# A change to a kernel

A Trainium2 kernel in raw Bass. Each change is traced through the code before it is run; then its result is given, and at the end why.

## The inputs

From the reference program:

~~~python
kernel_name = 'mk_conv_seq_d2_conv_nchw64_685f7f'
~~~

The reference program's inputs, by name, type and shape:

~~~text
x: float32 [32, 64, 56, 56]
L0_conv_W2: float32 [8, 8, 36]
L0_conv_b2: float32 [64]
L0_conv_W3: float32 [8, 8, 120]
L0_conv_b3: float32 [64]
L0_conv_beta2: float32 [1, 64, 1, 1]
L0_conv_beta3: float32 [1, 64, 1, 1]
L1_conv_w_inside: float32 [64, 64, 1, 1]
L1_conv_gamma1: float32 [64]
L1_conv_beta1: float32 [64]
L1_conv_mean1: float32 [64]
L1_conv_var1: float32 [64]
L1_conv_w_dw: float32 [64, 1, 3, 3]
L1_conv_gamma2: float32 [64]
L1_conv_beta2: float32 [64]
L1_conv_mean2: float32 [64]
L1_conv_var2: float32 [64]
~~~

## The kernel

This version passes the check below.

~~~python
from contextlib import ExitStack
import numpy as np
import concourse.bass as bass
import concourse.mybir as mybir
F32 = mybir.dt.float32
F32R = mybir.dt.float32r
ALU = mybir.AluOpType
ACT = mybir.ActivationFunctionType
AX = mybir.AxisListType
C, H, W = 64, 56, 56
HW = H * W
G, CPG = 8, 8
EPS = 1e-5
NCH = 7
LAG_T, LAG_U, LAG_R, LAG_Y = 2, 2, 4, 4
CH = HW // NCH
NT = 25
KEYS = [128] * 24 + [64]
MAIN = 3072
PIECE = MAIN // 2
BUDGET = 4400
BETWEEN = 500
REM = HW - MAIN
GROUPS = [range(a, b) for a, b in ((0, 4), (4, 8), (8, 12), (12, 16), (16, 19), (19, 22), (22, 25))]
BATCHES = [range(0, 7), range(7, 13), range(13, 19), range(19, 25)]
RING = 10
QC = 392
HALF = 1536
def group_of(t):
    return next(g for g, r in enumerate(GROUPS) if t in r)
def batch_of(t):
    return next(b for b, r in enumerate(BATCHES) if t in r)
class Fill:
    def __init__(self, kind, n, i, j, step):
        self.kind, self.n, self.i, self.j, self.step = kind, n, i, j, step
        if kind in "gr":
            self.ops = [(t, 0) for t in BATCHES[i]]
            self.cost = 115 if kind == "g" else 35
        elif kind == "o":
            self.ops = [(t, h) for t in GROUPS[i] for h in range(2)]
            self.cost = 348
        else:
            self.ops = [(t, q) for t in GROUPS[i] for q in range(4)]
            self.cost = 179
def plan(n_img, budget, between):
    pre = []
    for n in range(n_img):
        for b, r in enumerate(BATCHES):
            pre.append(Fill("r", n, b, 0, NT * n + r[0] - 3))
            pre.append(Fill("g", n, b, 0, -3 if n == 0 else NT * (n - 1) + 10 + 3 * b))
    pre.sort(key=lambda f: f.step)
    main = []
    for n in range(n_img):
        for g, r in enumerate(GROUPS):
            step = NT * n + r[-1] + 3
            main += [Fill("o", n, g, p, step) for p in range(4)]
            main += [Fill("z", n, g, i, step) for i in range(2)]
    steps, fills, ended = {}, [], {}
    s, cur, at = -3, None, 0
    while pre or main or cur:
        left, todo = budget, ([], [])
        while left > 0 or s < 0:
            if cur is None:
                if pre and pre[0].step <= s:
                    cur = pre.pop(0)
                elif main and main[0].step <= s:
                    cur = main.pop(0)
                else:
                    break
                fills.append(cur)
                at = 0
            part = int(left <= budget - between)
            todo[part].append((len(fills) - 1, at))
            left -= cur.cost
            at += 1
            if at == len(cur.ops):
                ended[len(fills) - 1] = s + 0.5 * part
                cur = None
        steps[s] = todo
        s += 1
    return steps, fills, ended, s
def build(nc, a, out, n_img):
    x = a["x"].rearrange("n c h w -> n c (h w)")
    yd = nc.dram_tensor("yd", (n_img, C, HW), F32, kind="Internal").ap()
    hld = nc.dram_tensor("hld", (n_img, 2, 32, HW), F32, kind="Internal").ap()
    layer0(nc, a, x, yd, hld, n_img)
    attention(nc, a, yd, hld, out.rearrange("n c h w -> n c (h w)"), n_img)
def layer0(nc, a, x, yd, hld, n_img):
    ctx = ExitStack()
    with ctx:
        def sb(name, shape, dt=F32):
            return ctx.enter_context(nc.sbuf_tensor("l0_" + name, shape, dt))
        def sem(name):
            return ctx.enter_context(nc.semaphore("l0_" + name))
        X2 = [sb(f"X2{i}", [128, HW]) for i in range(2)]
        X4 = [sb(f"X4{i}", [128, HW]) for i in range(2)]
        YO = [sb(f"YO{i}", [128, HW]) for i in range(2)]
        HO = sb("HO", [64, HW], F32R)
        LO = sb("LO", [64, HW], F32R)
        XX = [sb(f"XX{i}", [128, CH], F32R) for i in range(4)]
        XB = [sb(f"XB{i}", [128, CH]) for i in range(8)]
        P2 = [sb(f"P2{i}", [128, CH]) for i in range(4)]
        U = [sb(f"U{i}", [128, CH]) for i in range(4)]
        self_ = sb("self", [128, 8, 128])
        sel = sb("sel", [128, 8, 128], F32R)
        R = sb("R", [128, 32])
        alpha = sb("alpha", [128, 1])
        W3 = sb("W3", [128, 4, 128])
        W2 = sb("W2", [128, 4, 128])
        be3 = sb("be3", [128, 4, 128])
        be2 = sb("be2", [128, 4, 128])
        bias = sb("bias", [128, 4])
        bt = sb("bt", [128, 3])
        A = [ctx.enter_context(nc.psum_tensor(f"l0_A{i}", [128, 512], F32)) for i in range(3)]
        B = [ctx.enter_context(nc.psum_tensor(f"l0_B{i}", [128, 512], F32)) for i in range(2)]
        T = [ctx.enter_context(nc.psum_tensor(f"l0_T{i}", [128, 512], F32)) for i in range(2)]
        Y = ctx.enter_context(nc.psum_tensor("l0_Y", [128, 512], F32))
        s_c = sem("c")
        s_ld = [sem(f"ld{i}") for i in range(2)]
        s_st = [sem(f"st{i}") for i in range(2)]
        s_ms = sem("ms")
        v_w = sem("vw")
        v_wt = sem("vwt")
        p_ab = sem("pab")
        p_t = sem("pt")
        p_r = sem("pr")
        a_xb = sem("axb")
        a_h = sem("ah")
        a_hy = sem("ahy")
        g_l = sem("gl")
        g_ly = sem("gly")
        v_p2 = sem("vp2")
        v_u = sem("vu")
        v_y = sem("vy")
        NU = NCH * n_img
        NQ = 4 * NU
        def loaded(eng, n):
            eng.wait_ge(s_ld[n % 2], 96 * (n // 2 + 1))
        def stored(eng, n):
            eng.wait_ge(s_st[n % 2], 128 * (n // 2 + 1))
        def cols(u):
            return slice((u % NCH) * CH, (u % NCH + 1) * CH)
        block = ctx.enter_context(nc.Block())
        @block.sync
        def _(e):
            for dst, src in ((self_[:, :, :], a["sel"]), (W3[:, :, :], a["W3"]), (W2[:, :, :], a["W2"]),
                             (R[:, :], a["R"]), (alpha[:, :], a["alpha"]), (bias[:, :], a["bias"]),
                             (be3[:, :, :].rearrange("p m c -> p (m c)"), a["be3"].partition_broadcast(128)),
                             (be2[:, :, :].rearrange("p m c -> p (m c)"), a["be2"].partition_broadcast(128))):
                e.dma_start(dst, src).then_inc(s_c, 16)
            def load(n):
                b = n % 2
                if n >= 2:
                    e.wait_ge(g_l, NCH * (n - 1))
                    e.wait_ge(v_y, NCH * (n - 1))
                else:
                    e.wait_ge(s_ms, 2)
                for h in range(2):
                    e.dma_start(X2[b][64 * h:64 * h + 64, :], x[n]).then_inc(s_ld[b], 16)
                for m in range(4):
                    e.dma_start(X4[b][32 * m:32 * m + 16, :], x[n, 16 * m:16 * m + 16]).then_inc(s_ld[b], 16)
            load(0)
            if n_img > 1:
                load(1)
            for n in range(n_img):
                e.wait_ge(v_y, NCH * (n + 1))
                for m in range(4):
                    e.dma_start(yd[n, 16 * m:16 * m + 16], YO[n % 2][32 * m:32 * m + 16, :])\
                     .then_inc(s_st[n % 2], 16)
                if n + 2 < n_img:
                    load(n + 2)
                e.wait_ge(a_hy, NCH * (n + 1))
                e.wait_ge(g_ly, NCH * (n + 1))
                for part, t in enumerate((HO, LO)):
                    for m in range(2):
                        e.dma_start(hld[n, part, 16 * m:16 * m + 16], t[32 * m:32 * m + 16, :].bitcast(F32))\
                         .then_inc(s_st[n % 2], 16)
            for n in range(max(0, n_img - 2), n_img):
                stored(e, n)
        def low_y(e, u):
            n = u // NCH
            e.wait_ge(a_hy, u + 1)
            if u % NCH == 0 and n >= 1:
                stored(e, n - 1)
            e.tensor_tensor(LO[:, cols(u)], YO[n % 2][0:64, cols(u)], HO[:, cols(u)].bitcast(F32),
                            ALU.subtract).then_inc(g_ly, 1)
        @block.gpsimd
        def _(e):
            for i in range(2):
                e.memset(X4[i][:, :], 0.0).then_inc(s_ms, 1)
            def low_x(u):
                e.wait_ge(a_h, u + 1)
                e.tensor_tensor(XX[u % 4][64:128, :], X2[(u // NCH) % 2][64:128, cols(u)],
                                XX[u % 4][64:128, :].bitcast(F32), ALU.subtract).then_inc(g_l, 1)
            low_x(0)
            low_x(1)
            for u in range(NU):
                if u + 2 < NU:
                    low_x(u + 2)
                if u >= 1:
                    low_y(e, u - 1)
            low_y(e, NU - 1)
        @block.scalar
        def _(e):
            def high_x(u):
                if u % NCH == 0:
                    loaded(e, u // NCH)
                if u >= 4:
                    e.wait_ge(p_ab, 4 * (u - 3))
                e.activation(XX[u % 4][:, :], X2[(u // NCH) % 2][:, cols(u)], ACT.Copy).then_inc(a_h, 1)
            def high_y(u):
                n = u // NCH
                e.wait_ge(v_y, u + 1)
                if u % NCH == 0 and n >= 1:
                    stored(e, n - 1)
                e.activation(HO[:, cols(u)], YO[n % 2][0:64, cols(u)], ACT.Copy).then_inc(a_hy, 1)
            high_x(0)
            high_x(1)
            for q in range(NQ):
                u = q // 4
                e.wait_ge(p_ab, q + 1)
                if q >= 8:
                    e.wait_ge(v_u, q - 7)
                e.activation(XB[q % 8][:, :], B[q % 2][:, 0:CH], ACT.Copy).then_inc(a_xb, 1)
                if q % 4 == 1 and u + 2 < NU:
                    high_x(u + 2)
                if q % 4 == 3 and u >= 2:
                    high_y(u - 2)
            for u in range(max(0, NU - 2), NU):
                high_y(u)
        @block.vector
        def _(e):
            k = [0]
            def link(ins):
                ins.then_inc(v_w, 1)
                k[0] += 1
                e.wait_ge(v_w, k[0])
            e.wait_ge(s_c, 16 * 8)
            link(e.tensor_copy(sel[:, :, :], self_[:, :, :]))
            link(e.tensor_tensor(W3[:, :, :], W3[:, :, :], be3[:, :, :], ALU.mult))
            link(e.tensor_scalar(W3[:, :, :], W3[:, :, :], 0.1, None, ALU.mult))
            link(e.tensor_tensor(W2[:, :, :], W2[:, :, :], be2[:, :, :], ALU.mult))
            link(e.tensor_tensor(W3[:, :, :], W3[:, :, :], W2[:, :, :], ALU.add))
            link(e.tensor_tensor(bt[:, 0:1], bias[:, 2:3], bias[:, 3:4], ALU.mult))
            link(e.tensor_scalar(bt[:, 1:2], bt[:, 0:1], 0.1, None, ALU.mult))
            link(e.tensor_tensor(bt[:, 2:3], bias[:, 0:1], bias[:, 1:2], ALU.mult))
            link(e.tensor_tensor(bt[:, 0:1], bt[:, 1:2], bt[:, 2:3], ALU.add))
            e.tensor_copy(bt[:, 1:2], bt[:, 0:1]).then_inc(v_wt, 1)
            e.wait_ge(v_wt, 1)
            def pairs(q):
                e.wait_ge(a_xb, q + 1)
                if q >= 4:
                    e.wait_ge(p_t, q - 3)
                e.scalar_tensor_tensor(out=P2[q % 4][:, :], in0=A[q % 3][:, 0:CH], scalar=alpha[:, 0:1],
                                       in1=XB[q % 8][:, :], op0=ALU.add, op1=ALU.mult).then_inc(v_p2, 1)
            def outer(q):
                e.wait_ge(p_t, q + 1)
                if q >= 4:
                    e.wait_ge(p_r, q - 3)
                e.tensor_tensor(U[q % 4][:, :], T[q % 2][:, 0:CH], XB[q % 8][:, :], ALU.mult).then_inc(v_u, 1)
            def close(u):
                n = u // NCH
                e.wait_ge(p_r, 4 * u + 4)
                if u % NCH == 0:
                    loaded(e, n)
                    if n >= 2:
                        stored(e, n - 2)
                        e.wait_ge(a_hy, NCH * (n - 1))
                        e.wait_ge(g_ly, NCH * (n - 1))
                e.scalar_tensor_tensor(out=YO[n % 2][:, cols(u)], in0=Y[:, 0:CH], scalar=bt[:, 0:1],
                                       in1=X4[n % 2][:, cols(u)], op0=ALU.add, op1=ALU.add).then_inc(v_y, 1)
            for i in range(NQ + LAG_Y):
                if i < NQ:
                    pairs(i)
                if 0 <= i - LAG_U < NQ:
                    outer(i - LAG_U)
                u, m = divmod(i - LAG_Y, 4)
                if m == 3 and 0 <= u < NU:
                    close(u)
        @block.tensor
        def _(e):
            for i in range(NQ + LAG_R):
                if i < NQ:
                    q, u, m = i, i // 4, i % 4
                    if q == 0:
                        e.wait_ge(v_wt, 1)
                    if m == 0:
                        e.wait_ge(g_l, u + 1)
                    if q >= 3:
                        e.wait_ge(v_p2, q - 2)
                    e.matmul(A[q % 3][:, 0:CH], sel[:, m, :], XX[u % 4][:, :], start=True, stop=True)
                    if q >= 2:
                        e.wait_ge(a_xb, q - 1)
                    e.matmul(B[q % 2][:, 0:CH], sel[:, 4 + m, :], XX[u % 4][:, :], start=True, stop=True)\
                     .then_inc(p_ab, 1)
                q = i - LAG_T
                if 0 <= q < NQ:
                    e.wait_ge(v_p2, q + 1)
                    if q >= 2:
                        e.wait_ge(v_u, q - 1)
                    e.matmul(T[q % 2][:, 0:CH], W3[:, q % 4, :], P2[q % 4][:, :], start=True, stop=True)\
                     .then_inc(p_t, 1)
                q = i - LAG_R
                if 0 <= q < NQ:
                    u, m = q // 4, q % 4
                    e.wait_ge(v_u, q + 1)
                    if m == 0 and u >= 1:
                        e.wait_ge(v_y, u)
                    e.matmul(Y[32 * m:32 * m + 32, 0:CH], R[:, :], U[q % 4][:, :], start=True, stop=True)\
                     .then_inc(p_r, 1)
def attention(nc, a, yd, hld, out, n_img):
    steps, fills, ended, s_end = plan(n_img, BUDGET, BETWEEN)
    total = NT * n_img
    index = {(f.kind, f.n, f.i, f.j): k for k, f in enumerate(fills)}
    ends = {}
    for k, s in ended.items():
        ends.setdefault(s, []).append(k)
    for n in range(n_img):
        for b, r in enumerate(BATCHES):
            assert ended[index["r", n, b, 0]] < NT * n + r[0]
            assert ended[index["g", n, b, 0]] < NT * n + 1
    for s in range(RING, total):
        n, t = divmod(s - RING, NT)
        assert ended[index["z", n, group_of(t), 1]] <= s
    ctx = ExitStack()
    with ctx:
        def sb(name, shape, dt=F32):
            return ctx.enter_context(nc.sbuf_tensor("at_" + name, shape, dt))
        def sem(name):
            return ctx.enter_context(nc.semaphore("at_" + name))
        ring = sb("ring", [128, RING, HW])
        THM = [sb(f"THM{i}", [128, HW], F32R) for i in range(2)]
        THS = sb("THS", [128, HW], F32R)
        YT = [sb(f"YT{i}", [65, 896]) for i in range(2)]
        GT = [sb(f"GT{i}", [128, NT, C]) for i in range(2)]
        SREM = sb("SREM", [128, 2, 7, REM])
        ACC = sb("ACC", [128, 4, QC])
        ZACC = sb("ZACC", [128, 2, QC])
        OUTB = sb("OUTB", [128, HW // 2])
        CIN = sb("CIN", [128, 30, 58])
        ZB = sb("ZB", [128, 30, 56])
        TMP = sb("TMP", [128, HW // 2])
        ZC = sb("ZC", [98, 32])
        MX = sb("MX", [128, 2 * NT, 3])
        NM = sb("NM", [128, 4])
        ZS = sb("ZS", [128, 4, 3])
        ZT = sb("ZT", [128, 4])
        RZ = sb("RZ", [128, 4])
        ones = sb("ones", [128, 32])
        WG = sb("WG", [65, C])
        bn1 = sb("bn1", [65, 5, C])
        bn2 = sb("bn2", [128, 5])
        bq = sb("bq", [128, 5])
        w9 = sb("w9", [128, 9])
        PS = ctx.enter_context(nc.psum_tensor("at_S", [128, MAIN], F32))
        AV = [ctx.enter_context(nc.psum_tensor(f"at_AV{i}", [128, 512], F32)) for i in range(2)]
        att = nc.dram_tensor("att", (2, C, HW), F32, kind="Internal").ap()
        zd = nc.dram_tensor("zd", (2, HW), F32, kind="Internal").ap()
        rzd = nc.dram_tensor("rzd", (2, HW), F32, kind="Internal").ap()
        s_c = sem("c")
        s_thm = [sem(f"thm{i}") for i in range(2)]
        s_ths = [sem(f"ths{i}") for i in range(2)]
        s_yt = [sem(f"yt{i}") for i in range(2)]
        s_acc = sem("acc")
        s_zc = sem("zc")
        s_rz = sem("rz")
        s_ep = sem("ep")
        s_out = sem("out")
        g_ms = sem("gms")
        g_w = sem("gw")
        g_done = sem("gdone")
        a_sq = sem("asq")
        v_w = sem("vw")
        v_wt = sem("vwt")
        v_ms = sem("vms")
        v_nm = sem("vnm")
        v_r = sem("vr")
        v_ev = sem("vev")
        v_rc = sem("vrc")
        pe_s = sem("pes")
        pe_f = sem("pef")
        a_p1 = sem("ap1")
        a_p2 = sem("ap2")
        block = ctx.enter_context(nc.Block())
        def ready_at(n):
            return ended[index["z", n, len(GROUPS) - 1, 1]]
        @block.sync
        def _(e):
            for dst, src in ((bn1[:, 0:4, :].rearrange("p a c -> p (a c)"), a["bn1"].partition_broadcast(65)),
                             (bn1[0:64, 4, :], a["wg"]), (bn2[:, 0:4], a["bn2"]), (w9[:, :], a["w9"])):
                e.dma_start(dst, src).then_inc(s_c, 16)
            e.wait_ge(g_ms, 3)
            def thm(n):
                if n >= 2:
                    e.wait_ge(pe_s, 2 * NT * (n - 1))
                for blk in range(4):
                    e.dma_start(THM[n % 2][32 * blk:32 * blk + 32, :].bitcast(F32), hld[n, blk % 2]).then_inc(s_thm[n % 2], 16)
            def ths(n, h):
                lo, hi = (0, HALF) if h == 0 else (HALF, HW)
                if n >= 1:
                    e.wait_ge(pe_s, 2 * (NT * (n - 1) + (12 if h == 0 else NT)))
                for blk in range(4):
                    e.dma_start(THS[32 * blk:32 * blk + 32, lo:hi].bitcast(F32), hld[n, blk // 2, :, lo:hi])\
                     .then_inc(s_ths[h], 16)
            def yt(n, b):
                k = 4 * n + b
                if k >= 2:
                    e.wait_ge(pe_f, index["g", (k - 2) // 4, (k - 2) % 4, 0] + 1)
                r = BATCHES[b]
                lo, hi = 128 * r[0], min(128 * (r[-1] + 1), HW)
                e.dma_start(YT[k % 2][0:64, 0:hi - lo], yd[n, :, lo:hi]).then_inc(s_yt[k % 2], 16)
            def acc_out(n, kind, i):
                e.wait_ge(v_ev, index[kind, n, len(GROUPS) - 1, i] + 1)
                if kind == "o":
                    for h in range(2):
                        q = 2 * i + h
                        e.dma_start(att[n % 2, :, QC * q:QC * q + QC], ACC[64 * h:64 * h + 64, i, :])\
                         .then_inc(s_acc, 16)
                else:
                    for j in range(4):
                        q = 4 * i + j
                        e.dma_start(zd[n % 2, QC * q:QC * q + QC].rearrange("(o q) -> o q", o=1),
                                    ZACC[32 * j:32 * j + 1, i, :]).then_inc(s_acc, 16)
            def z_in(n):
                e.wait_ge(s_acc, 256 * (n + 1))
                e.dma_start(ZC[:, :], zd[n % 2].rearrange("(p f) -> p f", f=32)).then_inc(s_zc, 16)
            def z_out(n):
                e.wait_ge(v_rc, n + 1)
                e.dma_start(rzd[n % 2].rearrange("(p f) -> p f", f=32), ZC[:, :]).then_inc(s_rz, 16)
                e.wait_ge(s_rz, 16 * (n + 1))
                if n >= 1:
                    e.wait_ge(g_done, n)
                    e.wait_ge(s_out, 32 * n)
                for h in range(2):
                    p = slice(64 * h, 64 * h + 64)
                    r0, r1, d0 = (0, 29, 1) if h == 0 else (27, 56, 0)
                    e.dma_start(ZB[p, d0:d0 + 29, :].rearrange("p r w -> p (r w)"),
                                rzd[n % 2, W * r0:W * r1].partition_broadcast(64)).then_inc(s_ep, 16)
                    e.dma_start(CIN[p, d0:d0 + 29, 1:57],
                                att[n % 2, :, W * r0:W * r1].rearrange("c (r w) -> c r w", w=W)).then_inc(s_ep, 16)
                    e.dma_start(OUTB[p, :], yd[n, :, HW // 2 * h:HW // 2 * (h + 1)]).then_inc(s_ep, 16)
            def store(n):
                e.wait_ge(g_done, n + 1)
                for h in range(2):
                    e.dma_start(out[n, :, HW // 2 * h:HW // 2 * (h + 1)], OUTB[64 * h:64 * h + 64, :])\
                     .then_inc(s_out, 16)
            todo = []
            for n in range(n_img):
                f = NT * n
                todo.append((f - NT + 0.2 if n >= 1 else -9, thm, (n,)))
                todo.append((f - NT + 13 if n >= 1 else -8, ths, (n, 0)))
                todo.append((f + 0.1 if n >= 1 else -7, ths, (n, 1)))
                for b in range(4):
                    k = index["g", n, b, 0]
                    todo.append((ended[k] - 5 + 0.01 * b if n >= 1 else -6 + 0.1 * b, yt, (n, b)))
                for kind, m in (("o", 4), ("z", 2)):
                    for i in range(m):
                        todo.append((ended[index[kind, n, len(GROUPS) - 1, i]] + 1, acc_out, (n, kind, i)))
                r = ready_at(n)
                todo.append((r + 1.5, z_in, (n,)))
                todo.append((r + 4, z_out, (n,)))
                todo.append((r + 15, store, (n,)))
            for _, f, args in sorted(todo, key=lambda v: v[0]):
                f(*args)
            e.wait_ge(s_out, 32 * n_img)
        @block.gpsimd
        def _(e):
            for t in (ones,):
                e.memset(t[:, :], 1.0).then_inc(g_ms, 1)
            e.memset(CIN[:, :, :], 0.0).then_inc(g_ms, 1)
            e.memset(ZB[:, :, :], 0.0).then_inc(g_ms, 1)
            k = [0]
            def link(ins):
                ins.then_inc(g_w, 1)
                k[0] += 1
                e.wait_ge(g_w, k[0])
            O3 = OUTB[:, :].rearrange("p (r w) -> p r w", w=W)
            T3 = TMP[:, :].rearrange("p (r w) -> p r w", w=W)
            e.wait_ge(v_wt, 1)
            for n in range(n_img):
                e.wait_ge(s_ep, 96 * (n + 1))
                link(e.tensor_tensor(CIN[:, :, 1:57], CIN[:, :, 1:57], ZB[:, :, :], ALU.mult))
                link(e.tensor_scalar(OUTB[:, :], OUTB[:, :], 1.0, bq[:, 4:5], ALU.mult, ALU.add))
                for i in range(3):
                    for j in range(3):
                        v = 3 * i + j
                        link(e.tensor_scalar(T3, CIN[:, i:i + 28, j:j + 56], w9[:, v:v + 1], 0.0,
                                             ALU.mult, ALU.add))
                        if v < 8:
                            link(e.tensor_tensor(O3, O3, T3, ALU.add))
                        else:
                            e.tensor_tensor(O3, O3, T3, ALU.add).then_inc(g_done, 1)
        @block.scalar
        def _(e):
            e.wait_ge(v_w, 2)
            e.activation(bn1[:, 3, :], bn1[:, 3, :], ACT.Sqrt).then_inc(a_sq, 1)
            e.activation(bn2[:, 3:4], bn2[:, 3:4], ACT.Sqrt).then_inc(a_sq, 1)
            def first(s):
                n, t = divmod(s, NT)
                k, i = KEYS[t], s % 4
                e.wait_ge(v_nm, s + 1)
                if s >= RING:
                    m, u = divmod(s - RING, NT)
                    e.wait_ge(pe_f, index["z", m, group_of(u), 1] + 1)
                b = batch_of(t)
                dst = ring[0:k, s % RING, :]
                for c, (lo, hi, src) in enumerate(((0, PIECE, PS[0:k, 0:PIECE]), (PIECE, MAIN, PS[0:k, PIECE:MAIN]),
                                                   (MAIN, HW, SREM[0:k, b % 2, t - BATCHES[b][0], :]))):
                    e.activation(dst[:, lo:hi], src, ACT.Exp, bias=NM[0:k, i:i + 1],
                                 accum_out=ZS[0:k, i, c:c + 1]).then_inc(a_p1, 1)
            def second(s):
                k, i = KEYS[s % NT], s % 4
                e.wait_ge(v_r, s + 1)
                v = ring[0:k, s % RING, :]
                e.activation(v, v, ACT.Exp, scale=RZ[0:k, i:i + 1]).then_inc(a_p2, 1)
            for s in range(total + 1):
                if s < total:
                    first(s)
                if s >= 1:
                    second(s - 1)
        @block.vector
        def _(e):
            k = [0]
            def link(ins):
                ins.then_inc(v_w, 1)
                k[0] += 1
                e.wait_ge(v_w, k[0])
            for i in range(2):
                e.memset(YT[i][64:65, :], 1.0).then_inc(v_ms, 1)
            e.wait_ge(s_c, 16 * 4)
            link(e.tensor_scalar(bn1[:, 3, :], bn1[:, 3, :], EPS, None, ALU.add))
            link(e.tensor_scalar(bn2[:, 3:4], bn2[:, 3:4], EPS, None, ALU.add))
            e.wait_ge(a_sq, 2)
            link(e.reciprocal(bn1[:, 3, :], bn1[:, 3, :]))
            link(e.tensor_tensor(bn1[:, 0, :], bn1[:, 0, :], bn1[:, 3, :], ALU.mult))
            link(e.tensor_tensor(bn1[:, 2, :], bn1[:, 2, :], bn1[:, 0, :], ALU.mult))
            link(e.tensor_tensor(WG[0:64, :], bn1[0:64, 4, :], bn1[0:64, 0, :], ALU.mult))
            link(e.tensor_tensor(WG[64:65, :], bn1[64:65, 1, :], bn1[64:65, 2, :], ALU.subtract))
            link(e.reciprocal(bq[:, 0:1], bn2[:, 3:4]))
            link(e.tensor_tensor(bq[:, 1:2], bn2[:, 0:1], bq[:, 0:1], ALU.mult))
            link(e.tensor_tensor(bq[:, 2:3], bn2[:, 2:3], bq[:, 1:2], ALU.mult))
            link(e.tensor_tensor(bq[:, 4:5], bn2[:, 1:2], bq[:, 2:3], ALU.subtract))
            e.tensor_scalar(w9[:, :], w9[:, :], bq[:, 1:2], float(W) / float(H), ALU.mult, ALU.mult)\
             .then_inc(v_wt, 1)
            def piecemax(s, c):
                n, t = divmod(s, NT)
                r, i = KEYS[t], s % (2 * NT)
                e.wait_ge(pe_s, 2 * s + c + 1)
                return e.tensor_reduce(MX[0:r, i, c:c + 1], PS[0:r, PIECE * c:PIECE * (c + 1)], axis=AX.X,
                                       op=ALU.max)
            def negmax(s):
                n, t = divmod(s, NT)
                r, i = KEYS[t], s % (2 * NT)
                link(piecemax(s, 1))
                if s >= 4:
                    e.wait_ge(a_p1, 3 * (s - 3))
                e.tensor_reduce(NM[0:r, s % 4:s % 4 + 1], MX[0:r, i, :], axis=AX.X, op=ALU.max, negate=True)\
                 .then_inc(v_nm, 1)
            def recip(s):
                r, i = KEYS[s % NT], s % 4
                e.wait_ge(a_p1, 3 * (s + 1))
                if s >= 4:
                    e.wait_ge(a_p2, s - 3)
                link(e.tensor_reduce(ZT[0:r, i:i + 1], ZS[0:r, i, :], axis=AX.X, op=ALU.add))
                e.reciprocal(RZ[0:r, i:i + 1], ZT[0:r, i:i + 1]).then_inc(v_r, 1)
            def evacuate(f):
                fl, src = fills[f], AV[f % 2]
                e.wait_ge(pe_f, f + 1)
                if fl.kind in "gr":
                    r = BATCHES[fl.i]
                    full = [t for t in r if KEYS[t] == 128]
                    spans = [(128, full[0], len(full))] + [(KEYS[t], t, 1) for t in r if KEYS[t] != 128]
                    for p, t0, m in spans:
                        o = t0 - r[0]
                        v = src[0:p, 64 * o:64 * (o + m)].rearrange("p (t c) -> p t c", c=64)
                        if fl.kind == "g":
                            ins = e.tensor_scalar(GT[fl.n % 2][0:p, t0:t0 + m, :], v, 0.0, 6.0, ALU.max, ALU.min)
                        else:
                            prev = 4 * fl.n + fl.i - 2
                            if prev >= 0:
                                pn, pb = divmod(prev, 4)
                                e.wait_ge(a_p1, 3 * (NT * pn + BATCHES[pb][-1] + 1))
                            e.tensor_copy(SREM[0:p, fl.i % 2, o:o + m, :], v)
                            i0 = NT * (fl.n % 2) + t0
                            ins = e.tensor_reduce(MX[0:p, i0:i0 + m, 2:3], v, axis=AX.X, op=ALU.max)
                elif fl.kind == "o":
                    v = ACC[:, fl.j, :]
                    if fl.i == 0:
                        if fl.n >= 1:
                            e.wait_ge(s_acc, 256 * fl.n)
                        ins = e.tensor_copy(v, src[:, 0:QC])
                    else:
                        ins = e.tensor_tensor(v, src[:, 0:QC], v, ALU.add)
                else:
                    v = ZACC[:, fl.j, :]
                    if fl.i == 0:
                        if fl.n >= 1:
                            e.wait_ge(s_acc, 256 * fl.n)
                        ins = e.tensor_copy(v, src[:, 0:QC])
                    else:
                        ins = e.tensor_tensor(v, src[:, 0:QC], v, ALU.add)
                ins.then_inc(v_ev, 1)
            rc = {int(ready_at(n)) + 4: n for n in range(n_img)}
            for s in range(-3, s_end + 5):
                if 0 <= s < total:
                    piecemax(s, 0)
                for f in ends.get(s, []):
                    evacuate(f)
                if 0 <= s < total:
                    negmax(s)
                if 1 <= s <= total:
                    recip(s - 1)
                for f in ends.get(s + 0.5, []):
                    evacuate(f)
                if s in rc:
                    n = rc[s]
                    e.wait_ge(s_zc, 16 * (n + 1))
                    e.reciprocal(ZC[:, :], ZC[:, :]).then_inc(v_rc, 1)
        @block.tensor
        def _(e):
            def scores(s, c):
                n, t = divmod(s, NT)
                r = KEYS[t]
                if t == 0 and c == 0:
                    e.wait_ge(s_thm[n % 2], 64 * (n // 2 + 1))
                    e.wait_ge(s_ths[0], 64 * (n + 1))
                if t == 12 and c == 0:
                    e.wait_ge(s_ths[1], 64 * (n + 1))
                lhs = THS[:, 128 * t:128 * t + r]
                if s >= 1:
                    e.wait_ge(a_p1, 3 * (s - 1) + c + 1)
                for q in range(PIECE * c, PIECE * (c + 1), 512):
                    ins = e.matmul(PS[0:r, q:q + 512], lhs, THM[n % 2][:, q:q + 512], start=True, stop=True)
                ins.then_inc(pe_s, 1)
            def op(f, i):
                fl = fills[f]
                dst = AV[f % 2]
                t, j = fl.ops[i]
                r = KEYS[t]
                if i == 0:
                    if f >= 2:
                        e.wait_ge(v_ev, f - 1)
                    if fl.kind == "g":
                        if fl.n == 0 and fl.i == 0:
                            e.wait_ge(v_wt, 1)
                        k = 4 * fl.n + fl.i
                        e.wait_ge(s_yt[k % 2], 16 * (k // 2 + 1))
                    elif fl.kind == "r":
                        e.wait_ge(s_thm[fl.n % 2], 64 * (fl.n // 2 + 1))
                        e.wait_ge(s_ths[0], 64 * (fl.n + 1))
                        if fl.i >= 1:
                            e.wait_ge(s_ths[1], 64 * (fl.n + 1))
                    else:
                        e.wait_ge(a_p2, NT * fl.n + GROUPS[fl.i][-1] + 1)
                        e.wait_ge(v_ev, index["g", fl.n, 3, 0] + 1)
                o = t - BATCHES[fl.i][0] if fl.kind in "gr" else 0
                slot = (NT * fl.n + t) % RING
                if fl.kind == "g":
                    ins = e.matmul(dst[0:r, 64 * o:64 * o + 64], YT[(4 * fl.n + fl.i) % 2][:, 128 * o:128 * o + r],
                                   WG[:, :], start=True, stop=True)
                elif fl.kind == "r":
                    ins = e.matmul(dst[0:r, 64 * o:64 * o + 64], THS[:, 128 * t:128 * t + r],
                                   THM[fl.n % 2][:, MAIN:HW], start=True, stop=True)
                elif fl.kind == "o":
                    q = QC * (2 * fl.j + j)
                    ins = e.matmul(dst[64 * j:64 * j + 64, 0:QC], GT[fl.n % 2][0:r, t, :], ring[0:r, slot, q:q + QC],
                                   start=(t == GROUPS[fl.i][0]), stop=(t == GROUPS[fl.i][-1]))
                else:
                    q = QC * (4 * fl.j + j)
                    ins = e.matmul(dst[32 * j:32 * j + 32, 0:QC], ones[0:r, :], ring[0:r, slot, q:q + QC],
                                   start=(t == GROUPS[fl.i][0]), stop=(t == GROUPS[fl.i][-1]))
                if i == len(fl.ops) - 1:
                    ins.then_inc(pe_f, 1)
            e.wait_ge(g_ms, 3)
            e.wait_ge(v_ms, 2)
            for s in range(-3, s_end):
                for c in range(2):
                    if 0 <= s < total:
                        scores(s, c)
                    for f, i in steps[s][c]:
                        op(f, i)
def tables():
    sel = np.zeros((128, 8, 128), np.float32)
    alpha = np.zeros((128, 1), np.float32)
    red = np.zeros((128, 32), np.float32)
    linear = {7: (0, 7), 0: (6, 0), **{b: (7, b) for b in range(1, 7)}}
    pair = {(a_, b): ((7, 0) if (a_, b) == (0, 7) else (a_, b)) for a_ in range(8) for b in range(a_, 8)}
    for gg in range(2):
        for row in linear.values():
            alpha[64 * gg + 8 * row[0] + row[1]] = 1.0
        for o in range(8):
            red[64 * gg + 8 * o:64 * gg + 8 * o + 8, 8 * gg + o] = 1.0
    for m in range(4):
        for gg in range(2):
            c0 = 16 * m + 8 * gg
            for ra, rb in pair.values():
                col = 64 * gg + 8 * ra + rb
                for part in range(2):
                    sel[64 * part + c0 + ra, m, col] = 1.0
            for ra in range(8):
                for rb in range(8):
                    for part in range(2):
                        sel[64 * part + c0 + rb, 4 + m, 64 * gg + 8 * ra + rb] = 1.0
    return sel, alpha, red, linear, pair
def lay_out(inputs):
    f = np.float32
    sel, alpha, red, linear, pair = tables()
    W2, W3 = np.asarray(inputs["L0_conv_W2"]), np.asarray(inputs["L0_conv_W3"])
    t3 = [(i, j, k) for i in range(8) for j in range(i, 8) for k in range(j, 8)]
    t2 = [(i, j) for i in range(8) for j in range(i, 8)]
    w3, w2 = np.zeros((128, 4, 128), f), np.zeros((128, 4, 128), f)
    for g in range(8):
        m, gg = divmod(g, 2)
        for o in range(8):
            for c, (i, j, k) in enumerate(t3):
                ra, rb = pair[j, k]
                w3[64 * gg + 8 * ra + rb, m, 64 * gg + 8 * o + i] = W3[g, o, c]
            for c, (i, j) in enumerate(t2):
                ra, rb = linear[j]
                w2[64 * gg + 8 * ra + rb, m, 64 * gg + 8 * o + i] = W2[g, o, c]
    def gapped(v):
        return np.concatenate([np.asarray(v).reshape(4, 16), np.zeros((4, 16), f)], 1).reshape(128)
    beta2, beta3 = (np.asarray(inputs[k]).reshape(C) for k in ("L0_conv_beta2", "L0_conv_beta3"))
    bias = np.stack([gapped(inputs["L0_conv_b2"]), gapped(beta2), gapped(inputs["L0_conv_b3"]), gapped(beta3)], 1)
    vec = {k: np.asarray(inputs["L1_conv_" + k]) for k in
           ("gamma1", "beta1", "mean1", "var1", "gamma2", "beta2", "mean2", "var2")}
    bn2 = np.stack([np.tile(vec[k], 2) for k in ("gamma2", "beta2", "mean2", "var2")], 1)
    w9 = np.asarray(inputs["L1_conv_w_dw"]).reshape(C, 9)
    return {
        "x": np.asarray(inputs["x"]),
        "sel": sel, "alpha": alpha, "R": red, "W3": w3, "W2": w2,
        "be3": np.repeat(beta3, 8), "be2": np.repeat(beta2, 8), "bias": bias,
        "bn1": np.concatenate([vec[k] for k in ("gamma1", "beta1", "mean1", "var1")]),
        "wg": np.asarray(inputs["L1_conv_w_inside"]).reshape(C, C).T,
        "bn2": bn2, "w9": np.concatenate([w9, w9], 0),
    }
def program(nc, arrays):
    a = {}
    for name, v in arrays.items():
        a[name] = nc.dram_tensor(f"in_{name}", v.shape, mybir.dt.from_np(v.dtype), kind="ExternalInput").ap()
    n_img = arrays["x"].shape[0]
    out = nc.dram_tensor("out_0", (n_img, C, H, W), F32, kind="ExternalOutput").ap()
    build(nc, a, out, n_img)
def kernel(**inputs):
    import concourse.bacc as bacc
    from concourse.bass_utils import run_bass_kernel_spmd
    arrays = {k: np.ascontiguousarray(v) for k, v in lay_out(inputs).items()}
    nc = bacc.Bacc("TRN2", target_bir_lowering=False, num_devices=1, dynamic_dma_scratch_size=1024)
    program(nc, arrays)
    r = run_bass_kernel_spmd(nc, [{f"in_{k}": v for k, v in arrays.items()}], core_ids=[0])
    return r.results[0]["out_0"]
~~~

## The check

Each version is built for the chip and then run in the instruction-level simulator with its race detector on. The run must end, and the outputs must be finite and agree with the reference within bounds. A version can fail by a data race, a semaphore race, a deadlock, NaN or inf, wrong values, a read of memory that it has not written, or a refusal by the build. The simulator fills memory that was never written with NaN and refuses most reads of bytes that still belong to an earlier tile.

## Change 1, to the kernel above

~~~diff
--- before.py
+++ after.py
@@ -18,8 +18,7 @@
 KEYS = [128] * 24 + [64]
 MAIN = 3072
 PIECE = MAIN // 2
-BUDGET = 4400
-BETWEEN = 500
+LAT = 90
 REM = HW - MAIN
 GROUPS = [range(a, b) for a, b in ((0, 4), (4, 8), (8, 12), (12, 16), (16, 19), (19, 22), (22, 25))]
 BATCHES = [range(0, 7), range(7, 13), range(13, 19), range(19, 25)]
@@ -31,54 +30,148 @@
 def batch_of(t):
     return next(b for b, r in enumerate(BATCHES) if t in r)
 class Fill:
-    def __init__(self, kind, n, i, j, step):
-        self.kind, self.n, self.i, self.j, self.step = kind, n, i, j, step
-        if kind in "gr":
-            self.ops = [(t, 0) for t in BATCHES[i]]
-            self.cost = 115 if kind == "g" else 35
-        elif kind == "o":
-            self.ops = [(t, h) for t in GROUPS[i] for h in range(2)]
-            self.cost = 348
-        else:
-            self.ops = [(t, q) for t in GROUPS[i] for q in range(4)]
-            self.cost = 179
-def plan(n_img, budget, between):
-    pre = []
+    def __init__(self, kind, n, i, j, first, last):
+        self.kind, self.n, self.i, self.j, self.first, self.last = kind, n, i, j, first, last
+        tiles = BATCHES[i] if kind in "gr" else GROUPS[i]
+        width = {"g": 1, "r": 1, "o": 2, "z": 4}[kind]
+        self.units = [[(t, h) for h in range(width)] for t in tiles]
+        self.cost = {"g": 115, "r": 110, "o": 700, "z": 720}[kind]
+        self.clear = {"g": 560, "r": 1100, "o": 520, "z": 520}[kind]
+def plan(n_img):
+    total = NT * n_img
+    pre, main = [], []
     for n in range(n_img):
         for b, r in enumerate(BATCHES):
-            pre.append(Fill("r", n, b, 0, NT * n + r[0] - 3))
-            pre.append(Fill("g", n, b, 0, -3 if n == 0 else NT * (n - 1) + 10 + 3 * b))
-    pre.sort(key=lambda f: f.step)
-    main = []
-    for n in range(n_img):
+            f = NT * n + r[0]
+            pre.append(Fill("r", n, b, 0, f - 4 if f else -1, f - 2 if f else -1))
+            f = NT * (n - 1) + 8 + 4 * b
+            pre.append(Fill("g", n, b, 0, f if n else -1, f + 3 if n else -1))
         for g, r in enumerate(GROUPS):
-            step = NT * n + r[-1] + 3
-            main += [Fill("o", n, g, p, step) for p in range(4)]
-            main += [Fill("z", n, g, i, step) for i in range(2)]
-    steps, fills, ended = {}, [], {}
-    s, cur, at = -3, None, 0
-    while pre or main or cur:
-        left, todo = budget, ([], [])
-        while left > 0 or s < 0:
-            if cur is None:
-                if pre and pre[0].step <= s:
-                    cur = pre.pop(0)
-                elif main and main[0].step <= s:
-                    cur = main.pop(0)
-                else:
-                    break
-                fills.append(cur)
-                at = 0
-            part = int(left <= budget - between)
-            todo[part].append((len(fills) - 1, at))
-            left -= cur.cost
-            at += 1
-            if at == len(cur.ops):
-                ended[len(fills) - 1] = s + 0.5 * part
-                cur = None
-        steps[s] = todo
-        s += 1
-    return steps, fills, ended, s
+            first = NT * n + r[-1]
+            main += [Fill("o", n, g, p, first, 0) for p in range(4)]
+            main += [Fill("z", n, g, i, first, 0) for i in range(2)]
+    pre.sort(key=lambda f: (f.last, f.kind == "g"))
+    inf = float("inf")
+    fills, ended, cleared = [], {}, {}
+    pe, dve = [], []
+    end_s, end_a, end_p2, end_m, end_r = {}, {}, {}, {}, {}
+    group_end, rests = {}, {}
+    tp = ta = td = 0.0
+    n_s = n_a = n_m = n_r = n_ev = 0
+    cur, at, t_fill = None, 0, {}
+    while pre or main or cur or n_r < total or n_ev < len(fills):
+        cand = []
+        if n_s < 2 * total:
+            s, h = divmod(n_s, 2)
+            cand.append((max(tp, 0 if s == 0 else end_a.get((s - 1, h), inf) + LAT), 0, "S"))
+        s_now = (n_s + 1) // 2
+        if cur is not None:
+            f = fills[cur]
+            cand.append((max(tp, t_fill[cur]), 1, "op"))
+        else:
+            k = len(fills)
+            free = -inf if k < 2 else cleared.get(k - 2, inf) + LAT
+            pick = None
+            if pre and pre[0].last < s_now:
+                pick = pre
+            elif main and max(end_p2.get(main[0].first, inf) + LAT, free) <= tp:
+                pick = main
+            elif pre and pre[0].first < s_now:
+                pick = pre
+            elif main:
+                pick = main
+            if pick:
+                f = pick[0]
+                t = max(tp, free, 0 if f.kind in "gr" else end_p2.get(f.first, inf) + LAT)
+                cand.append((t, 1, "new"))
+        best_p = min(cand) if cand else (inf, 9, "")
+        if n_a < total * 2 + 1:
+            s, part = divmod(n_a, 2)
+            if part == 0 and s < total:
+                free = 0.0
+                if s >= RING:
+                    m, u = divmod(s - RING, NT)
+                    free = group_end.get((m, group_of(u)), inf) + LAT
+                t_a = max(ta, end_m.get(s, inf) + LAT, free)
+            elif part == 0:
+                t_a = ta
+            else:
+                t_a = ta if s == 0 else max(ta, end_r.get(s - 1, inf) + LAT)
+        else:
+            t_a = inf
+        cv = []
+        if n_m < 3 * total:
+            s, part = divmod(n_m, 3)
+            if part < 2:
+                cv.append((max(td, end_s.get((s, part), inf) + LAT), 1, "M"))
+            else:
+                cv.append((max(td, end_m[s, 1] + 120, rests.get((s // NT, batch_of(s % NT)), inf)), 0, "nm"))
+        if n_r < total:
+            cv.append((max(td, end_a.get((n_r, 2), inf) + LAT), 2, "r"))
+        if n_ev < len(fills) and n_ev in ended:
+            t = max(td, t_fill[n_ev] + LAT)
+            s, part = divmod(n_m, 3)
+            work = {0: 3700, 1: 2000, 2: 200}[part]
+            slack = part != 2 and max(t, td) + fills[n_ev].clear + work < ta
+            cv.append((t, 0.5 if slack else 3, "ev"))
+        best_v = min(cv) if cv else (inf, 9, "")
+        if min(best_p[0], t_a, best_v[0]) == inf:
+            raise ValueError("the plan is stuck")
+        if t_a <= best_p[0] and t_a <= best_v[0]:
+            s, part = divmod(n_a, 2)
+            if part == 0 and s < total:
+                end_a[s, 0] = t_a + 1420
+                end_a[s, 1] = t_a + 1510 + 1420
+                end_a[s, 2] = ta = t_a + 3020 + 330
+            elif part == 1 and s >= 1:
+                end_p2[s - 1] = ta = t_a + 2800
+            n_a += 1
+            if n_a == 2 * total:
+                n_a += 1
+                end_p2[total - 1] = ta = max(ta, end_r.get(total - 1, ta)) + 2800
+        elif best_p[0] <= best_v[0]:
+            t, _, what = best_p
+            if what == "S":
+                s, h = divmod(n_s, 2)
+                tp = end_s[s, h] = t + 660
+                pe.append(("S", s, h))
+                n_s += 1
+            else:
+                if what == "new":
+                    fills.append(pick.pop(0))
+                    cur, at = len(fills) - 1, 0
+                f = fills[cur]
+                pe.append(("op", cur, at))
+                t_fill[cur] = tp = t + f.cost
+                at += 1
+                if at == len(f.units):
+                    ended[cur] = (n_s - 1) // 2
+                    if f.kind == "z" and f.j == 1:
+                        group_end[f.n, f.i] = tp
+                    cur = None
+        else:
+            t, _, what = best_v
+            if what == "M":
+                s, part = divmod(n_m, 3)
+                td = end_m[s, part] = t + 1670
+                dve.append(("M", s, part))
+                n_m += 1
+            elif what == "nm":
+                s = n_m // 3
+                td = end_m[s] = t + 70
+                dve.append(("nm", s))
+                n_m += 1
+            elif what == "r":
+                td = end_r[n_r] = t + 160
+                dve.append(("r", n_r))
+                n_r += 1
+            else:
+                td = cleared[n_ev] = t + fills[n_ev].clear
+                if fills[n_ev].kind == "r":
+                    rests[fills[n_ev].n, fills[n_ev].i] = td + 120
+                dve.append(("ev", n_ev))
+                n_ev += 1
+    return pe, dve, fills, ended
 def build(nc, a, out, n_img):
     x = a["x"].rearrange("n c h w -> n c (h w)")
     yd = nc.dram_tensor("yd", (n_img, C, HW), F32, kind="Internal").ap()
@@ -309,19 +402,9 @@
                     e.matmul(Y[32 * m:32 * m + 32, 0:CH], R[:, :], U[q % 4][:, :], start=True, stop=True)\
                      .then_inc(p_r, 1)
 def attention(nc, a, yd, hld, out, n_img):
-    steps, fills, ended, s_end = plan(n_img, BUDGET, BETWEEN)
+    pe_order, dve_order, fills, ended = plan(n_img)
     total = NT * n_img
     index = {(f.kind, f.n, f.i, f.j): k for k, f in enumerate(fills)}
-    ends = {}
-    for k, s in ended.items():
-        ends.setdefault(s, []).append(k)
-    for n in range(n_img):
-        for b, r in enumerate(BATCHES):
-            assert ended[index["r", n, b, 0]] < NT * n + r[0]
-            assert ended[index["g", n, b, 0]] < NT * n + 1
-    for s in range(RING, total):
-        n, t = divmod(s - RING, NT)
-        assert ended[index["z", n, group_of(t), 1]] <= s
     ctx = ExitStack()
     with ctx:
         def sb(name, shape, dt=F32):
@@ -374,6 +457,7 @@
         v_wt = sem("vwt")
         v_ms = sem("vms")
         v_nm = sem("vnm")
+        v_m = sem("vm")
         v_r = sem("vr")
         v_ev = sem("vev")
         v_rc = sem("vrc")
@@ -546,12 +630,13 @@
                 n, t = divmod(s, NT)
                 r, i = KEYS[t], s % (2 * NT)
                 e.wait_ge(pe_s, 2 * s + c + 1)
-                return e.tensor_reduce(MX[0:r, i, c:c + 1], PS[0:r, PIECE * c:PIECE * (c + 1)], axis=AX.X,
-                                       op=ALU.max)
+                e.tensor_reduce(MX[0:r, i, c:c + 1], PS[0:r, PIECE * c:PIECE * (c + 1)], axis=AX.X,
+                                op=ALU.max).then_inc(v_m, 1)
             def negmax(s):
                 n, t = divmod(s, NT)
                 r, i = KEYS[t], s % (2 * NT)
-                link(piecemax(s, 1))
+                e.wait_ge(v_m, 2 * s + 2)
+                e.wait_ge(v_ev, index["r", n, batch_of(t), 0] + 1)
                 if s >= 4:
                     e.wait_ge(a_p1, 3 * (s - 3))
                 e.tensor_reduce(NM[0:r, s % 4:s % 4 + 1], MX[0:r, i, :], axis=AX.X, op=ALU.max, negate=True)\
@@ -563,6 +648,9 @@
                     e.wait_ge(a_p2, s - 3)
                 link(e.tensor_reduce(ZT[0:r, i:i + 1], ZS[0:r, i, :], axis=AX.X, op=ALU.add))
                 e.reciprocal(RZ[0:r, i:i + 1], ZT[0:r, i:i + 1]).then_inc(v_r, 1)
+            def shares(n):
+                e.wait_ge(s_zc, 16 * (n + 1))
+                e.reciprocal(ZC[:, :], ZC[:, :]).then_inc(v_rc, 1)
             def evacuate(f):
                 fl, src = fills[f], AV[f % 2]
                 e.wait_ge(pe_f, f + 1)
@@ -600,22 +688,13 @@
                     else:
                         ins = e.tensor_tensor(v, src[:, 0:QC], v, ALU.add)
                 ins.then_inc(v_ev, 1)
-            rc = {int(ready_at(n)) + 4: n for n in range(n_img)}
-            for s in range(-3, s_end + 5):
-                if 0 <= s < total:
-                    piecemax(s, 0)
-                for f in ends.get(s, []):
-                    evacuate(f)
-                if 0 <= s < total:
-                    negmax(s)
-                if 1 <= s <= total:
-                    recip(s - 1)
-                for f in ends.get(s + 0.5, []):
-                    evacuate(f)
-                if s in rc:
-                    n = rc[s]
-                    e.wait_ge(s_zc, 16 * (n + 1))
-                    e.reciprocal(ZC[:, :], ZC[:, :]).then_inc(v_rc, 1)
+            acts = {"M": piecemax, "nm": negmax, "r": recip, "ev": evacuate}
+            for n in range(n_img):
+                late = dve_order.index(("ev", index["z", n, len(GROUPS) - 1, 1])) + 14
+                dve_order.insert(late, ("rc", n))
+            acts["rc"] = shares
+            for what, *args in dve_order:
+                acts[what](*args)
         @block.tensor
         def _(e):
             def scores(s, c):
@@ -632,10 +711,10 @@
                 for q in range(PIECE * c, PIECE * (c + 1), 512):
                     ins = e.matmul(PS[0:r, q:q + 512], lhs, THM[n % 2][:, q:q + 512], start=True, stop=True)
                 ins.then_inc(pe_s, 1)
-            def op(f, i):
+            def unit(f, i):
                 fl = fills[f]
                 dst = AV[f % 2]
-                t, j = fl.ops[i]
+                t = fl.units[i][0][0]
                 r = KEYS[t]
                 if i == 0:
                     if f >= 2:
@@ -655,30 +734,30 @@
                         e.wait_ge(v_ev, index["g", fl.n, 3, 0] + 1)
                 o = t - BATCHES[fl.i][0] if fl.kind in "gr" else 0
                 slot = (NT * fl.n + t) % RING
-                if fl.kind == "g":
-                    ins = e.matmul(dst[0:r, 64 * o:64 * o + 64], YT[(4 * fl.n + fl.i) % 2][:, 128 * o:128 * o + r],
-                                   WG[:, :], start=True, stop=True)
-                elif fl.kind == "r":
-                    ins = e.matmul(dst[0:r, 64 * o:64 * o + 64], THS[:, 128 * t:128 * t + r],
-                                   THM[fl.n % 2][:, MAIN:HW], start=True, stop=True)
-                elif fl.kind == "o":
-                    q = QC * (2 * fl.j + j)
-                    ins = e.matmul(dst[64 * j:64 * j + 64, 0:QC], GT[fl.n % 2][0:r, t, :], ring[0:r, slot, q:q + QC],
-                                   start=(t == GROUPS[fl.i][0]), stop=(t == GROUPS[fl.i][-1]))
-                else:
-                    q = QC * (4 * fl.j + j)
-                    ins = e.matmul(dst[32 * j:32 * j + 32, 0:QC], ones[0:r, :], ring[0:r, slot, q:q + QC],
-                                   start=(t == GROUPS[fl.i][0]), stop=(t == GROUPS[fl.i][-1]))
-                if i == len(fl.ops) - 1:
+                for _, j in fl.units[i]:
+                    if fl.kind == "g":
+                        ins = e.matmul(dst[0:r, 64 * o:64 * o + 64], YT[(4 * fl.n + fl.i) % 2][:, 128 * o:128 * o + r],
+                                       WG[:, :], start=True, stop=True)
+                    elif fl.kind == "r":
+                        ins = e.matmul(dst[0:r, 64 * o:64 * o + 64], THS[:, 128 * t:128 * t + r],
+                                       THM[fl.n % 2][:, MAIN:HW], start=True, stop=True)
+                    elif fl.kind == "o":
+                        q = QC * (2 * fl.j + j)
+                        ins = e.matmul(dst[64 * j:64 * j + 64, 0:QC], GT[fl.n % 2][0:r, t, :], ring[0:r, slot, q:q + QC],
+                                       start=(t == GROUPS[fl.i][0]), stop=(t == GROUPS[fl.i][-1]))
+                    else:
+                        q = QC * (4 * fl.j + j)
+                        ins = e.matmul(dst[32 * j:32 * j + 32, 0:QC], ones[0:r, :], ring[0:r, slot, q:q + QC],
+                                       start=(t == GROUPS[fl.i][0]), stop=(t == GROUPS[fl.i][-1]))
+                if i == len(fl.units) - 1:
                     ins.then_inc(pe_f, 1)
             e.wait_ge(g_ms, 3)
             e.wait_ge(v_ms, 2)
-            for s in range(-3, s_end):
-                for c in range(2):
-                    if 0 <= s < total:
-                        scores(s, c)
-                    for f, i in steps[s][c]:
-                        op(f, i)
+            for what, f, i in pe_order:
+                if what == "S":
+                    scores(f, i)
+                else:
+                    unit(f, i)
 def tables():
     sel = np.zeros((128, 8, 128), np.float32)
     alpha = np.zeros((128, 1), np.float32)
~~~

### Trace

1. The diff, hunk by hunk.
 - Constants: `BUDGET` and `BETWEEN` go, `LAT` comes.
 - `Fill`/`plan`: a timed event model now returns `pe`, `dve`, `fills`, `ended`.
 - `attention` head: asserts and `ends` go.
 - New semaphore `v_m`.
 - `piecemax` increments `v_m`; `negmax` waits on `v_m` and `v_ev`, and loses its `link`.
 - New `shares` (ZC, `s_zc`, `v_rc`).
 - The Vector loop runs `dve_order`, with `rc` inserted 14 places after an `ev`.
 - `op` becomes `unit`, issuing all h of a tile; the PE loop runs `pe_order`.

2. Names. `s_end`, `ends`, `steps` and `BUDGET` have no remaining reader. `ready_at` still uses `ended`, now an integer step. `inf` is bound before `free = -inf`. `pick` is read only after the same trip set it. This closes.

3. First trips of `plan`. With n_s=0 the S candidate (0,0) beats "new" (0,1), so S(0,0) ends at 660 and S(0,1) at 1320. S(1,0) is at inf. Every fill with last=-1 then qualifies, sorted r(0,0), g(0,0..3). k=2 must have `cleared[0]`. Each entry is appended only after the modelled entries it depends on. Generation order is thus a topological order of all modelled dependencies, and each queue is a subsequence of it. Deadlock can come only from waits left out of the model, or from the Sync queue.

4. `negmax`. Does `v_m` ≥ 2s+2 mean both pieces of s? M parts go 0, 1, then nm, so s=0 needs 2 and s=7 needs 16. Both are exact, since Vector alone increments. Column 2 of MX comes from the r evacuation. nm is scheduled only once `rests` holds its batch, so the wait `index["r",...]+1` names an earlier Vector entry. The Trainium skill's vector page warns that program order does not make a same-engine read-after-write safe; these two waits close that.

5. SREM wait: `e.wait_ge(a_p1, 3 * (NT * pn + BATCHES[pb][-1] + 1))` is not modelled. Can it block Vector for ever? r(0,2) has f=13, first=9, so it is picked at s_now≥10, after S(9,0). That S waits `a_p1` ≥ 3·8+1=25, and the evacuation needs 21. r(1,0): S(22,0) needs 64, the evacuation 57. r(1,1): S(28,0) needs 82, the evacuation 75. It is always met.

6. AV banks. PE fill f waits `v_ev` ≥ f-1, and evacuations stay in f order. ACC read-modify-write is six fills apart. Evacuation f waits `pe_f`, whose fill waited for evacuation f-2, so the older ACC write has completed. Fills never interleave with one another because `cur` finishes first. o halves and z quarters write different quadrants, and r/g do not accumulate, so a `start` clears no open sum. S writes six other banks.

7. PS. S(s,c) waits `a_p1` for s-1, which followed `v_nm`, which followed both `v_m` increments. Reads by Vector therefore end before the overwrite, with the old `link` gone.

8. Ring. `first(s)` still waits on `pe_f` of the z fill for s-10, so the removed asserts took no wait with them. The tail: at n_a=2·total, `end_p2[total-1]` is estimated as ta+2800, perhaps before r(total-1) is listed. Could a last-group evacuation precede that recip? The recip is ready at end_a+90, the evacuation only after end_p2 plus fill cost. On a tie, priority 2 beats 3, and slack is false because t exceeds ta. So recip comes first.

9. GT and THS reuse. g(2,0) needs s_now>33, hence S(33+) and first(32), which needed group 6 of image 0. All o of image 0 are then already ahead on PE. ths(1,0) waits `pe_s` 24; r(0,1) precedes S(11,1), since first(7) needs it. ths(1,1) waits 50, after r(0,3). r(1,1) is picked after S(28), so its wait on `s_ths[1]`=128 can be met.

10. Sync order, start: thm(0), ths(0,0), ths(0,1), yt(0,0), yt(0,1), then yt(0,2), waiting `pe_f`≥2. Fill 1 is g(0,0), needing only what was issued already. yt(1,0) has key at most about 7, before ths(1,0) at 13. A later yt(1,1) sits behind a wait on S(11,1), which is generated before g(1,1) (first=12).

11. `rc`. Fill z(0,6,1) must end before first(32), so r0≤32. z_in is at most 33.5 and z_out at most 36. rc lies 14 Vector entries past the evacuation, about three steps. Can z_out hold back a yt that Vector needs before rc? yt(2,0) has ended ≤37 or so, key about 28–32. g(2,1) ends at 37 or later and would be stuck behind z_out only if ended > r0+9, while rc comes near r0+4. yt(2,2) has key ≥36.02 and waits for g(2,0). No cycle appears. For the last image `insert` clamps to the end of the list, after its own `ev`.

12. `s_acc` wait on ev o(1,0,0): 16 DMAs × 16 = 256, from acc_out with keys ≤ r0+1. Sync entries before them (thm(2) on `pe_s` 50, yt(2,0) and yt(2,1) on image-1 g fills) depend on nothing behind that evacuation. So it is met.

13. GT to PE: `v_ev` ≥ index g(n,3)+1. For n=0 g(0,3) is fill 4 or so, listed long before tile 3's second pass; for n=1 its last is 23. Its evacuation waits on no o fill, so this closes.

14. Weighing. No new unguarded access was found. The riskiest is MX read by `negmax` without `link`, closed by `e.wait_ge(v_m, 2 * s + 2)` and the `v_ev` wait. What risk remains is a queue cycle around rc and z_out, where the margins are several steps. The forecast is a pass.

Verdict before the run: it passes the check (chance of passing: 84 in 100).

### Result

The version passed the check.

## Why change 1 passed

A near version failed with a data race:

~~~text
RaceCondition: Single-core race (core 0)
READ(at_MX) without proper synchronization with prior op WRITE(at_MX) which is DVE instruction #2044, but this READ is only synchronized with DVE instructions through #2042.
Prior Instruction I-28589 : DVE TensorReduce out=[dt.float32@at_MX_set+2:[[150, 128], [3, 7]]] in=[dt.float32@at_AV0_set:[[512, 128], [64, 7], [1, 64]]] op=AluOpType.max axis=AxisListType.X  update:S[at_vev]++1
Current Instruction I-28591 : DVE TensorReduce wait:S[at_vm]>=2 out=[dt.float32@at_NM_set:[[4, 128], [1, 1]]] in=[dt.float32@at_MX_set:[[150, 128], [1, 3]]] op=AluOpType.max axis=AxisListType.X negate=True  update:S[at_vnm]++1
~~~

From that version to this one:

~~~diff
--- before.py
+++ after.py
@@ -56,5 +56,5 @@
     pe, dve = [], []
     end_s, end_a, end_p2, end_m, end_r = {}, {}, {}, {}, {}
-    group_end = {}
+    group_end, rests = {}, {}
     tp = ta = td = 0.0
     n_s = n_a = n_m = n_r = n_ev = 0
@@ -106,5 +106,5 @@
                 cv.append((max(td, end_s.get((s, part), inf) + LAT), 1, "M"))
             else:
-                cv.append((max(td, end_m[s, 1] + 120), 0, "nm"))
+                cv.append((max(td, end_m[s, 1] + 120, rests.get((s // NT, batch_of(s % NT)), inf)), 0, "nm"))
         if n_r < total:
             cv.append((max(td, end_a.get((n_r, 2), inf) + LAT), 2, "r"))
@@ -168,4 +168,6 @@
             else:
                 td = cleared[n_ev] = t + fills[n_ev].clear
+                if fills[n_ev].kind == "r":
+                    rests[fills[n_ev].n, fills[n_ev].i] = td + 120
                 dve.append(("ev", n_ev))
                 n_ev += 1
@@ -635,4 +637,5 @@
                 r, i = KEYS[t], s % (2 * NT)
                 e.wait_ge(v_m, 2 * s + 2)
+                e.wait_ge(v_ev, index["r", n, batch_of(t), 0] + 1)
                 if s >= 4:
                     e.wait_ge(a_p1, 3 * (s - 3))
~~~

The weakest place is column 2 of `MX`. `negmax` reduces `MX[0:r, i, :]`, three columns: `piecemax` fills two, the "r" evacuation fills `MX[0:p, i0:i0 + m, 2:3]`. The parent listed that evacuation first, then `link(piecemax(s, 1))`. Its `v_w` wait was on a later Vector instruction, so the checker counted the evacuation as covered. The change drops that link, and the plan can place the evacuation after both piece maxima.

The near version waited on `v_m` alone. In its message the read waits `S[at_vm]>=2`, so s = 0. The unsynchronized write is a max from `at_AV0` into `at_MX_set+2`, seven tiles, updating `at_vev`: the evacuation of r(0,0). That write is DVE #2044, while the wait reaches #2042, likely the second piece maximum.

Here `e.wait_ge(v_ev, index["r", n, batch_of(t), 0] + 1)` names that increment. The `rests` term keeps the "nm" entry behind the evacuation in `dve_order`, so Vector does not wait on its own later instruction (that half alone: not run).

The deciding rule comes from the message, and the Trainium skill's Vector page agrees: same-engine order does not make a read-after-write safe.

On a chip. No chip run of this version is shown, and a pass in the simulator leaves that open.

The trace in hindsight. The forecast was right. Step 4 decided it: it named column 2 of `MX`, the `v_ev` wait and the `rests` ordering.

Step 5 is false in "S(22,0) needs 64": r(1,0) has first = 21, so S(21,0) is what is already issued, needing 3·20+1 = 61. That still exceeds 57, so its conclusion stands.

Step 13 is false in "waits on no o fill": that evacuation waits `pe_f` ≥ f+1, a count that includes earlier o fills. They are met first, so nothing changes.

Step 10's "sits behind" holds only if g(1,1) ends at step 18 or later, since the key of yt(1,1) is that step less 4.99 and ths(1,0) has 13; otherwise yt(1,1) comes first and needs no such wait.

Step 11 is false by one in "only if ended > r0+9": the key is `ended[k] - 5 + 0.01 * b`, so with b = 1 an end at r0+9 already sorts after z_out at r0+4. The step also rests on estimates ("about three steps", "near r0+4"). Steps 9 to 12 assume later images. The pass settles the queue doubts for the inputs run.

To carry over. When a Vector schedule is reordered and a completion wait is removed, list every writer of the bytes the next instruction reads, and check that a remaining wait covers each one, same-engine writers included.
